# A change to a kernel

A Trainium2 kernel in Tile for eight cores. Each change is traced through the code before it is run; then its result is given, and at the end why.

## The inputs

From the reference program:

~~~python
kernel_name = 'mk_xattn_ffn_d1_seqx_r8_5b2e82'
~~~

The reference program's inputs, by name, type and shape, before any split over the cores:

~~~text
x: bfloat16 [16, 128, 128]
ctx_1024: bfloat16 [16, 128, 128]
L0_xattn_Wq: bfloat16 [128, 128]
L0_xattn_bq: bfloat16 [128]
L0_xattn_Wk: bfloat16 [128, 128]
L0_xattn_bk: bfloat16 [128]
L0_xattn_Wv: bfloat16 [128, 128]
L0_xattn_bv: bfloat16 [128]
L0_xattn_Wo: bfloat16 [128, 128]
L0_xattn_bo: bfloat16 [128]
L0_ffn_w1: bfloat16 [4, 128, 512]
L0_ffn_b1: bfloat16 [4, 512]
L0_ffn_w2: bfloat16 [4, 512, 128]
L0_ffn_b2: bfloat16 [4, 128]
L0_ffn_wr: bfloat16 [128, 4]
L0_ffn_br: bfloat16 [4]
~~~

## The kernel

This version passes the check below.

~~~python
import numpy as np
import concourse.bass as bass
import concourse.tile as tile
from concourse import mybir
from concourse.libnrt import PhysicalAddress, get_dma_mask_from_physical, logical_to_physical_core_id
BF = mybir.dt.bfloat16
F32 = mybir.dt.float32
ALU = mybir.AluOpType
ACT = mybir.ActivationFunctionType
AX = mybir.AxisListType
ET = mybir.EngineType
R8 = float(1.0 / np.sqrt(8.0))
EPS = 1e-5
def _bf16_terms(x, n):
    r = []
    for _ in range(n):
        b = np.float32(np.sqrt(max(x, 0.0)))
        b = (b.view(np.uint32) & np.uint32(0xFFFF0000)).view(np.float32)
        r.append(float(b))
        x -= float(b) ** 2
    return r
EPS3 = _bf16_terms(128 * EPS, 3)
def input_shard_spec():
    sh = (("core_a", "core_b", "hbm"), None, None)
    return {"x": sh, "ctx_1024": sh}
def _bc(ap, axis, n):
    a = ap.unsqueeze(axis)
    shape = list(a.shape)
    shape[axis] = n
    return a.broadcast_to(shape)
def kernel(tc, ins, outs):
    nc = tc.nc
    out = outs[0]
    g = lambda n: ins[n]
    with (
        tc.sbuf_pool(name="sb", bufs=1) as sb,
        tc.psum_pool(name="ps", bufs=2) as ps,
    ):
        with tc.manual_schedule(engines={ET.Activation, ET.DVE, ET.PE, ET.SP, ET.Pool}):
            o_sb = body(tc, nc, g, sb, ps)
        got = nc.dram_tensor("gathered", [8, 2, 128, 128], BF, kind="Internal")
        mark = nc.dram_tensor("mark", [1, 1], BF, kind="Internal")
        halves = [got[:, b, :, :] for b in range(2)]
        res = out[:, :, :].rearrange("(r b) s d -> b r s d", b=2)
        with tc.collective(replica_groups=[list(range(8))], shared_outs=halves, sems=2) as cc:
            for arm in tc.SwitchCoreId([ET.Pool, ET.SP]):
                rank = arm.logical % 8
                root = [logical_to_physical_core_id(arm.logical - rank + r, arm.node_id_4, trn_type="TRN2") for r in range(8)]
                to = PhysicalAddress.from_phys(root[0], node_id=arm.node_id_4)
                mask = get_dma_mask_from_physical(int(arm) % 128, root[0])
                for b in range(2):
                    cc.remote_dma(got[rank, b, :, :], o_sb[b][:], remote_sem=cc.sems[b], pid=to.pnc, routing_id=to.rid, dma_engine_mask=mask)
                if rank == 0:
                    nc.sync.dma_start(out=mark[:, :], in_=o_sb[1][0:1, 0:1])
                    for b in range(2):
                        total = sum(get_dma_mask_from_physical(p, root[0]).bit_count() for p in root)
                        cc.wait_inc(cc.sems[b], total, acquire=[halves[b]])
                        nc.sync.dma_start(out=res[b], in_=halves[b])
def body(tc, nc, g, sb, ps):
    V, S, PE, GP = nc.vector, nc.scalar, nc.tensor, nc.gpsimd
    def T(shape, name, dt=BF):
        return sb.tile(shape, dt, name=name)
    def P(tag, name, dt=F32):
        return ps.tile([128, 512 if dt == F32 else 1024], dt, name=name, tag=tag)
    def mm(o, l, r, start=False, stop=True):
        PE.matmul(o, l, r, start=start, stop=stop, skip_group_check=True)
    x_sb, c_sb = T([128, 2, 128], "x_sb"), T([128, 2, 128], "c_sb")
    wq, wk, wv, wo = (T([128, 128], n) for n in ("wq", "wk", "wv", "wo"))
    w1, w2 = T([128, 4, 512], "w1"), T([128, 4, 4, 128], "w2")
    w1r, w1c = T([128, 4, 512], "w1r"), T([128, 4, 512], "w1c")
    wr, wrr, wrd = T([128, 4], "wr"), T([128, 4], "wrr"), T([128, 4], "wrd", F32)
    wrh, wrl = T([128, 4], "wrh"), T([128, 4], "wrl")
    bqk, boc = T([128, 2], "bqk"), T([128, 1], "boc")
    bor, xb = T([128, 128], "bor"), T([128, 2, 128], "xb", F32)
    epr, bob = T([128, 4], "epr"), T([128, 128], "bob")
    b1T = T([128, 4, 4], "b1T")
    b2p, bvp = T([128, 128], "b2p"), T([128, 128], "bvp")
    D = nc.sync.dma_start
    D(out=wq[:], in_=g("L0_xattn_Wq")[:, :])
    S.dma_start(out=c_sb[:], in_=g("ctx_1024")[:, :, :].rearrange("b s d -> s b d"))
    D(out=x_sb[:], in_=g("x")[:, :, :].rearrange("b s d -> s b d"))
    S.dma_start(out=wk[:], in_=g("L0_xattn_Wk")[:, :])
    D(out=bqk[:, 1:2], in_=g("L0_xattn_bk")[:].unsqueeze(1))
    D(out=bqk[:, 0:1], in_=g("L0_xattn_bq")[:].unsqueeze(1))
    S.preload_act_table_set("natural_log_exp_and_others")
    sh = T([128, 160], "sh")
    ident = sh[:, 15:143]
    blk = T([128, 16], "blk")
    msk = T([128, 16, 16], "msk")
    kte, kto = T([128, 2, 144], "kte"), T([128, 2, 144], "kto")
    row0 = T([128, 128], "row0")
    gb, gbp = T([128, 4, 4], "gb"), T([128, 16, 4], "gbp")
    nmk = T([128, 4, 4, 4], "nmk")
    one, cen = T([128, 4], "one"), T([128, 128], "cen")
    lg = T([128, 2, 8], "lg", F32)
    mhalf, eps, ve = T([128, 1], "mhalf", F32), T([128, 1], "eps", F32), T([128, 2], "ve", F32)
    zz = T([128, 128], "zz")
    xT2 = T([128, 2, 128], "xT2")
    V.memset(zz[:], 0.0)
    V.memset(sh[:], 0.0)
    V.memset(blk[:], 1.0)
    V.memset(msk[:], 0.0)
    V.memset(eps[:], EPS)
    V.memset(kte[:], 0.0)
    V.memset(kto[:], 0.0)
    V.memset(bvp[:], 0.0)
    V.memset(row0[:], 0.0)
    V.memset(row0[0:1, :], 1.0)
    V.memset(xT2[:], 1.0)
    GP.affine_select(out=sh[:], in_=sh[:], pattern=[[-1, 160]], compare_op=ALU.not_equal, fill=1.0, base=15, channel_multiplier=1)
    GP.affine_select(out=blk[:], in_=blk[:], pattern=[[-8, 16]], compare_op=ALU.is_ge, fill=0.0, base=0, channel_multiplier=1)
    GP.affine_select(out=blk[:], in_=blk[:], pattern=[[8, 16]], compare_op=ALU.is_ge, fill=0.0, base=7, channel_multiplier=-1)
    GP.affine_select(out=msk[:], in_=msk[:], pattern=[[-1, 16], [0, 16]], compare_op=ALU.is_ge, fill=-1.0e30, base=0, channel_multiplier=1)
    GP.memset(one[:], 1.0)
    GP.memset(nmk[:], 1.0)
    GP.affine_select(out=nmk[:], in_=nmk[:], pattern=[[1, 4], [0, 4], [-1, 4]], compare_op=ALU.not_equal, fill=0.0, base=0, channel_multiplier=0)
    GP.tensor_scalar(out=cen[:], in0=ident, scalar1=-1.0 / 128, scalar2=None, op0=ALU.add)
    blkq = T([128, 16], "blkq")
    GP.tensor_scalar(out=blkq[:], in0=blk[:], scalar1=bqk[:, 0:1], scalar2=R8, op0=ALU.mult, op1=ALU.mult)
    GP.memset(mhalf[:], -0.5)
    GP.memset(wrl[:], 0.0)
    GP.memset(lg[:], -1.0e30)
    GP.memset(b2p[:], 0.0)
    GP.memset(epr[:], 0.0)
    for i, e in enumerate(EPS3):
        GP.memset(epr[0:1, i:i + 1], e)
    D(out=wv[:], in_=g("L0_xattn_Wv")[:, :])
    D(out=w1[:], in_=g("L0_ffn_w1")[:, :, :].rearrange("e d h -> d e h"))
    D(out=bvp[0:1, :], in_=g("L0_xattn_bv")[:].unsqueeze(0))
    D(out=boc[:], in_=g("L0_xattn_bo")[:].unsqueeze(1))
    D(out=bor[:], in_=g("L0_xattn_bo")[:].unsqueeze(0).broadcast_to([128, 128]))
    D(out=w1r[:], in_=g("L0_ffn_w1")[:, 127, :].unsqueeze(0).broadcast_to([128, 4, 512]))
    D(out=wo[:], in_=g("L0_xattn_Wo")[:, :])
    with nc.allow_non_contiguous_dma("2048 biases"):
        D(out=b1T[:], in_=g("L0_ffn_b1")[:, :].rearrange("e (p j) -> p e j", j=4))
    D(out=w1c[127:128, :, :], in_=g("L0_ffn_b1")[:, :].unsqueeze(0))
    D(out=w2[:], in_=g("L0_ffn_w2")[:, :, :].rearrange("e (h j) d -> h e j d", j=4))
    D(out=wr[:], in_=g("L0_ffn_wr")[:, :])
    D(out=wrr[:], in_=g("L0_ffn_wr")[127, :].unsqueeze(0).broadcast_to([128, 4]))
    D(out=wrh[127:128, :], in_=g("L0_ffn_br")[:].unsqueeze(0))
    D(out=b2p[0:4, :], in_=g("L0_ffn_b2")[:, :])
    ws = T([128, 1], "ws", F32)
    wqc = T([128, 128], "wqc")
    V.tensor_reduce(out=ws[:], in_=wq[:], axis=AX.X, op=ALU.add)
    V.scalar_tensor_tensor(out=wqc[:], in0=ws[:].broadcast_to([128, 128]), scalar=-1.0 / 128, in1=wq[:], op0=ALU.mult, op1=ALU.add)
    cT, xT = T([128, 2, 128], "cT"), T([128, 2, 128], "xT")
    wkT, wvT, wqT = (T([128, 128], n) for n in ("wkT", "wvT", "wqT"))
    woT = T([128, 2, 128], "woT")
    st1 = T([128, 2, 6], "st1", F32)
    mv1 = T([128, 2, 2], "mv1", F32)
    ln1 = T([128, 2], "ln1", F32)
    std1, rst1 = T([128, 2], "std1", F32), T([128, 2], "rst1", F32)
    dmy = P("o", "dmy")
    def warm(n, t):
        for _ in range(n):
            mm(t[:, 384:512], zz[:], zz[:], start=True)
    warm(23, dmy)
    cT_p = P("tr", "cT_p", BF)
    for b in range(2):
        PE.transpose(cT_p[:, b * 128:(b + 1) * 128], c_sb[:, b, :], ident)
    V.tensor_copy(cT[:].rearrange("p b s -> p (b s)"), cT_p[:, 0:256])
    wq_p = P("tr", "wq_p", BF)
    PE.transpose(wq_p[:, 0:128], wqc[:], ident)
    S.copy(wqT[:], wq_p[:, 0:128])
    xT_p = P("o", "xT_p", BF)
    for b in range(2):
        PE.transpose(xT_p[:, b * 128:(b + 1) * 128], x_sb[:, b, :], ident)
    V.tensor_copy(xT[:].rearrange("p b s -> p (b s)"), xT_p[:, 0:256])
    wk_p = P("o", "wk_p", BF)
    PE.transpose(wk_p[:, 0:128], wk[:], ident)
    S.copy(wkT[:], wk_p[:, 0:128])
    for b in range(2):
        V.bn_stats(out=st1[:, b, :], in_=x_sb[:, b, :])
    q_p, k_p = [P("s", "q_p0"), P("s", "q_p1")], [P("h", "k_p0e"), P("h", "k_p0o"), P("o", "k_p1")]
    qT = T([128, 2, 128], "qT")
    warm(3, q_p[0])
    mm(q_p[0][:, 0:128], wqT[:], xT[:, 0, :], start=True)
    for i in range(2):
        mm(k_p[i][:, 0:128], wkT[:], cT[:, 0, :], start=True)
    mm(k_p[2][:, 0:128], wkT[:], cT[:, 1, :], start=True)
    mm(q_p[1][:, 0:128], wqT[:], xT[:, 1, :], start=True)
    V.tensor_scalar(out=kte[:, 0, 15:143], in0=k_p[0][:, 0:128], scalar1=bqk[:, 1:2], scalar2=None, op0=ALU.add)
    for b in range(2):
        V.bn_aggr(out=mv1[:, b, :], in_=st1[:, b, :])
    S.mul(qT[:, 0, :], q_p[0][:, 0:128], R8)
    S.activation(kto[:, 0, 14:142], k_p[1][:, 0:128], ACT.Identity, bias=bqk[:, 1:2])
    pr = [T([128, 16, 128], f"pr{b}") for b in range(2)]
    sc = [None, None]
    def qk_mul(b, r, u0, n):
        base = (kte, kto)[r][:, b, 2 * u0:2 * u0 + 128]
        src = bass.AP(tensor=base.tensor, offset=base.offset, ap=[base.ap[0], [2, n], [1, 128]])
        o = pr[b][:].rearrange("p (u r) s -> p r u s", r=2)[:, r, u0:u0 + n, :]
        V.tensor_tensor(out=o, in0=_bc(qT[:, b, :], 1, n), in1=src, op=ALU.mult)
    def qk_mm(b, r, u0, n):
        if sc[b] is None:
            sc[b] = P("s", f"sc{b}")
        for u in range(u0, u0 + n):
            w = 2 * u + r
            mm(sc[b][:, w * 16:w * 16 + 16], pr[b][:, w, :], blk[:], start=(w == 0), stop=False)
    dg = T([128, 2, 128], "dg")
    kb = T([128, 32], "kb")
    kbw = T([128, 2, 256], "kbw")
    v = T([128, 2, 128], "v")
    def w1_sub(eng, e):
        eng.tensor_tensor(out=w1c[0:127, e, :], in0=w1[0:127, e, :], in1=w1r[0:127, e, :], op=ALU.subtract)
    def wr_sub():
        GP.tensor_tensor(out=wrd[0:127, :], in0=wr[0:127, :], in1=wrr[0:127, :], op=ALU.subtract)
        GP.tensor_copy(wrh[0:127, :], wrd[0:127, :])
        GP.tensor_tensor(out=wrl[0:127, :], in0=wrd[0:127, :], in1=wrh[0:127, :], op=ALU.subtract)
    qk_mul(0, 0, 0, 8)
    qk_mul(0, 1, 0, 4)
    qk_mul(0, 1, 4, 4)
    kb_p, kbw_p = [None, None], [None, None]
    def kb_mm(b):
        kb_p[b] = P("tr", f"kb_p{b}")
        mm(kb_p[b][:, 0:16], kte[:, b, 15:143], blkq[:], start=True)
        S.copy(kb[:, b * 16:(b + 1) * 16], kb_p[b][:, 0:16])
    def kbw_seed(b):
        kbw_p[b] = P("h", f"kbw_p{b}")
        mm(kbw_p[b][:, 0:256], ident, msk[:].rearrange("p w c -> p (w c)"), start=True, stop=False)
    def kbw_mm(b):
        for w in range(16):
            mm(kbw_p[b][:, w * 16:(w + 1) * 16], sh[:, w:w + 128], kb[:, b * 16:(b + 1) * 16], stop=(w == 15))
    def kbw_ev(b):
        S.copy(kbw[:, b, :], kbw_p[b][:, 0:256])
    def fill(n, t):
        for _ in range(n):
            mm(t[:, 384:512], zz[:], zz[:])
    kb_mm(0)
    kbw_seed(0)
    kbw_seed(1)
    S.activation(kte[:, 1, 15:143], k_p[2][:, 0:128], ACT.Identity, bias=bqk[:, 1:2])
    S.mul(qT[:, 1, :], q_p[1][:, 0:128], R8)
    fill(4, kbw_p[1])
    kbw_mm(0)
    S.activation(ln1[:], mv1[:, :, 1], ACT.Ln, bias=eps[:])
    S.activation(std1[:], ln1[:], ACT.Exp, scale=0.5)
    V.tensor_scalar(out=dg[:, 0, :], in0=ident, scalar1=std1[:, 0:1], scalar2=None, op0=ALU.mult)
    GP.tensor_scalar(out=dg[:, 1, :], in0=ident, scalar1=std1[:, 1:2], scalar2=None, op0=ALU.mult)
    kbw_ev(0)
    qk_mul(1, 0, 0, 8)
    qk_mm(0, 0, 0, 8)
    kb_mm(1)
    fill(4, kbw_p[1])
    S.activation(kto[:, 1, 14:142], k_p[2][:, 0:128], ACT.Identity, bias=bqk[:, 1:2])
    S.activation(rst1[:], ln1[:], ACT.Exp, scale=-0.5)
    qk_mm(0, 1, 0, 4)
    wv_p = P("o", "wv_p", BF)
    PE.transpose(wv_p[:, 0:128], wv[:], ident)
    S.copy(wvT[:].rearrange("p (d h) -> p h d", d=8), wv_p[:, 0:128].rearrange("p (h d) -> p h d", d=8))
    qk_mm(0, 1, 4, 4)
    mm(sc[0][:, 0:256], dg[:, 0, :], kbw[:, 0, :], stop=False)
    kbw_mm(1)
    S.activation(bob[:], zz[:], ACT.Identity, bias=boc[:])
    kbw_ev(1)
    nm = T([128, 2, 16], "nm")
    a = [T([128, 16, 16], f"a{b}") for b in range(2)]
    ash = [T([128, 16, 16], f"ash{b}") for b in range(2)]
    def maxes(b):
        V.tensor_reduce(out=nm[:, b, :], in_=sc[b][:, 0:256].rearrange("p (w h) -> p h w", w=16), axis=AX.X, op=ALU.max, negate=True)
        mm(sc[b][:, 0:256], ident, _bc(nm[:, b, :], 1, 16))
        S.activation(a[b][:].rearrange("p w h -> p (w h)"), sc[b][:, 0:256], ACT.Exp, scale=rst1[:, b:b + 1])
    def shifts(b):
        for h in range(2):
            ap_ = P("tr", f"ash_p{b}{h}")
            for w in range(8 * h, 8 * h + 8):
                c = (w - 8 * h) * 16
                mm(ap_[:, c:c + 16], sh[:, 30 - w:158 - w], a[b][:, w, :], start=(c == 0), stop=(c == 112))
            S.copy(ash[b][:, 8 * h:8 * h + 8, :].rearrange("p w h -> p (w h)"), ap_[:, 0:128])
    sm_p = [None]
    def sums(b):
        if sm_p[0] is None:
            sm_p[0] = P("h", "sm_p")
        for w in range(16):
            mm(sm_p[0][:, b * 16:(b + 1) * 16], ident, a[b][:, w, :], start=(w == 0), stop=(w == 15))
    v_p = P("o", "v_p")
    for b in range(2):
        mm(v_p[:, b * 128:(b + 1) * 128], row0[:], bvp[:].rearrange("o (h d) -> o d h", d=8), start=(b == 0), stop=False)
    for b in range(2):
        mm(v_p[:, b * 128:(b + 1) * 128], cT[:, b, :], wvT[:])
    fill(4, v_p)
    maxes(0)
    S.copy(v[:].rearrange("p b c -> p (b c)"), v_p[:, 0:256])
    qk_mm(1, 0, 0, 8)
    qk_mul(1, 1, 0, 8)
    w1_sub(V, 3)
    qk_mm(1, 1, 0, 4)
    qk_mm(1, 1, 4, 4)
    mm(sc[1][:, 0:256], dg[:, 1, :], kbw[:, 1, :], stop=False)
    GP.tensor_tensor(out=xb[:], in0=x_sb[:], in1=_bc(bor[:], 1, 2), op=ALU.add)
    wop = T([128, 128], "wop")
    GP.tensor_copy(wop[:].rearrange("o (d h) -> o d h", d=8), wo[:].rearrange("o (h d) -> o d h", d=8))
    w1_sub(GP, 0)
    w1_sub(GP, 1)
    wr_sub()
    w1_sub(GP, 2)
    shifts(0)
    wo_p = P("o", "wo_p")
    mm(wo_p[:, 0:128], wop[:], ident, start=True)
    mm(wo_p[:, 128:256], wop[:], cen[:])
    S.copy(woT[:].rearrange("p c d -> p (c d)"), wo_p[:, 0:256])
    maxes(1)
    sums(0)
    pv = [T([128, 16, 128], f"pv{b}") for b in range(2)]
    o_p = [None, None]
    def av(b, w0, n):
        V.tensor_tensor(
            out=pv[b][:, w0:w0 + n, :].rearrange("p w (d h) -> p w d h", h=16),
            in0=_bc(v[:, b, :].rearrange("p (d h) -> p d h", h=16), 1, n),
            in1=_bc(ash[b][:, w0:w0 + n, :], 2, 8), op=ALU.mult)
    def av_mm(b, w0, n):
        if o_p[b] is None:
            o_p[b] = P("o", f"o_p{b}")
        for w in range(w0, w0 + n):
            mm(o_p[b][:, 0:128], pv[b][:, w, :], sh[:, w:w + 128], start=(w == 0), stop=(w == 15))
    r16, rc = T([128, 2, 16], "r16", F32), T([128, 2, 128], "rc")
    rT = T([128, 2, 128], "rT", F32)
    oT = T([128, 2, 128], "oT")
    x2_p, x2T_p = [None, None], [None, None]
    sq, rst2 = T([128, 131], "sq"), T([128, 2], "rst2")
    x2, x2T = T([128, 2, 128], "x2", F32), T([128, 2, 128], "x2T", F32)
    def recip(b):
        V.reciprocal(r16[:, b, :], sm_p[0][:, b * 16:(b + 1) * 16])
    def rc_bc(b):
        V.tensor_copy(rc[:, b, :].rearrange("p (d h) -> p d h", h=16), _bc(r16[:, b, :], 1, 8))
    def r_tr(b, ev):
        t = P("tr", f"rT_p{b}")
        mm(t[:, 0:128], rc[:, b, :], ident, start=True)
        ev(rT[:, b, :], t[:, 0:128])
    def norm(b):
        V.tensor_tensor(out=oT[:, b, :], in0=o_p[b][:, 0:128], in1=rT[:, b, :], op=ALU.mult)
    def x2c_seed(b):
        t = x2_p[b] = P("s", f"x2_p{b}")
        mm(t[:, 0:128], xT[:, b, :], cen[:], start=True, stop=False)
        mm(t[:, 0:128], bob[:], cen[:], stop=False)
        mm(t[:, 128:131], row0[:], epr[:, 0:3], stop=False)
    def x2T_seed(b):
        t = x2T_p[b] = P("tr", f"x2T_p{b}")
        mm(t[:, 0:128], cen[:], xT[:, b, :], start=True, stop=False)
        mm(t[:, 0:128], cen[:], bob[:], stop=False)
    def x2c_mm(b):
        mm(x2_p[b][:, 0:128], oT[:, b, :], woT[:, 1, :])
        mm(x2T_p[b][:, 0:128], woT[:, 1, :], oT[:, b, :])
    def ln2_stats(b):
        S.activation(sq[:], x2_p[b][:, 0:131], ACT.Square, scale=float(1.0 / np.sqrt(128.0)), accum_out=ve[:, b:b + 1])
        GP.tensor_tensor(out=rst2[:, b:b + 1], in0=ve[:, b:b + 1], in1=mhalf[:], op=ALU.pow)
    def x2T_ev(b):
        V.tensor_copy(x2T[:, b, :], x2T_p[b][:, 0:128])
    rb_p = [None, None]
    def x2_mm(b, tag):
        t = rb_p[b] = P(tag, f"rb_p{b}")
        mm(t[:, 128:256], oT[:, b, :], woT[:, 0, :], start=True)
    def ln2_norm(b):
        mm(rb_p[b][:, 0:128], rst2[:, b:b + 1].broadcast_to([128, 128]), ident)
        V.tensor_tensor(out=xT2[0:127, b, :], in0=rb_p[b][0:127, 0:128], in1=x2T[0:127, b, :], op=ALU.mult)
    def x2_add(b):
        V.tensor_tensor(out=x2[:, b, :], in0=rb_p[b][:, 128:256], in1=xb[:, b, :], op=ALU.add)
    RT = T([128, 4], "RT")
    top, hs = T([128, 2, 8], "top", F32), T([128, 2], "hs", F32)
    th, gt = T([128, 2, 4], "th", F32), T([128, 2, 4], "gt", F32)
    def router_mm(b):
        l_p = P("tr", f"l_p{b}")
        mm(l_p[:, 0:4], xT2[:, b, :], wrh[:], start=True, stop=False)
        mm(l_p[:, 0:4], xT2[:, b, :], wrl[:])
        return l_p
    def router(b):
        V.max(out=top[:, b, :], in_=lg[:, b, :])
        V.tensor_scalar(out=hs[:, b:b + 1], in0=top[:, b, 0:1], scalar1=top[:, b, 1:2], scalar2=-0.5, op0=ALU.add, op1=ALU.mult)
    def gates(b):
        S.activation(th[:, b, :], lg[:, b, 0:4], ACT.Tanh, bias=hs[:, b:b + 1])
        V.tensor_scalar(out=th[:, b, :], in0=th[:, b, :], scalar1=1.0, scalar2=0.5, op0=ALU.add, op1=ALU.mult)
        V.scalar_tensor_tensor(out=gt[:, b, :], in0=lg[:, b, 0:4], scalar=top[:, b, 1:2], in1=th[:, b, :], op0=ALU.is_ge, op1=ALU.mult)
    yv = {}
    hT = [[T([128, 512], f"hT{b}{e}") for e in range(4)] for b in range(2)]
    acc = T([128, 2, 128], "acc", F32)
    o_sb = [T([128, 128], f"o_sb{b}") for b in range(2)]
    w1j = w1c[:].rearrange("d e (p j) -> d e j p", j=4)
    h_ps = {}
    def gelu(b, e):
        S.activation(hT[b][e][:], h_ps[b, e][:], ACT.Gelu)
    def hw1(b, e, tag, act=True):
        h_p = h_ps[b, e] = P(tag, f"h{b}{e}")
        for j in range(4):
            mm(h_p[:, j * 128:(j + 1) * 128], w1j[:, e, j, :], xT2[:, b, :], start=(j == 0), stop=(j == 3))
        if act:
            gelu(b, e)
    def yseed(b, es, tag):
        t = P(tag, f"y_p{b}{es[0]}")
        for k, e in enumerate(es):
            yv[b, e] = t[:, k * 128:(k + 1) * 128]
            mm(yv[b, e], RT[:, e:e + 1].broadcast_to([128, 128]), ident, start=(k == 0), stop=False)
    def yw2(b, e):
        for j in range(4):
            mm(yv[b, e], hT[b][e][:, j * 128:(j + 1) * 128], w2[:, e, j, :], stop=(j == 3))
    def combine(b, e):
        V.scalar_tensor_tensor(
            out=o_sb[b][:] if e == 3 else acc[:, b, :], in0=yv[b, e], scalar=gt[:, b, e:e + 1],
            in1=x2[:, b, :] if e == 0 else acc[:, b, :], op0=ALU.mult, op1=ALU.add)
    av(0, 0, 4)
    av(0, 4, 4)
    recip(0)
    av(0, 8, 4)
    rc_bc(0)
    av(0, 12, 4)
    av_mm(0, 0, 4)
    shifts(1)
    S.preload_act_table(ACT.Gelu)
    S.activation(gb[:], b1T[:], ACT.Gelu)
    av_mm(0, 4, 4)
    r_tr(0, V.tensor_copy)
    av_mm(0, 8, 4)
    x2c_seed(0)
    av(1, 0, 4)
    av_mm(0, 12, 4)
    norm(0)
    x2T_seed(0)
    sums(1)
    x2c_mm(0)
    ln2_stats(0)
    av(1, 4, 4)
    av(1, 8, 4)
    recip(1)
    x2T_ev(0)
    V.tensor_tensor(out=gbp[:], in0=_bc(gb[:].rearrange("p e j -> p (e j)"), 2, 4), in1=nmk[:].rearrange("p e j f -> p (e j) f"), op=ALU.mult)
    rc_bc(1)
    av_mm(1, 0, 8)
    av_mm(1, 8, 4)
    x2_mm(0, "h")
    av(1, 12, 4)
    ln2_norm(0)
    r_tr(1, S.copy)
    c_p = P("o", "c_p")
    mm(c_p[:, 0:4], b2p[:], one[:], start=True, stop=False)
    for k in range(16):
        mm(c_p[:, 0:4], w2[:, k // 4, k % 4, :], gbp[:, k, :], stop=(k == 15))
    av_mm(1, 12, 4)
    x2_add(0)
    hw1(0, 0, "h")
    x2c_seed(1)
    x2T_seed(1)
    norm(1)
    hw1(0, 1, "h", False)
    V.tensor_copy(RT[:], c_p[:, 0:4])
    x2c_mm(1)
    ln2_stats(1)
    gelu(0, 1)
    x2T_ev(1)
    l0 = router_mm(0)
    V.tensor_copy(lg[:, 0, 0:4], l0[:, 0:4])
    router(0)
    hw1(0, 2, "s")
    yseed(0, (0, 1), "o")
    hw1(0, 3, "h", False)
    x2_mm(1, "tr")
    yw2(0, 0)
    yseed(0, (2, 3), "tr")
    ln2_norm(1)
    x2_add(1)
    gates(0)
    gelu(0, 3)
    yw2(0, 1)
    hw1(1, 0, "h")
    combine(0, 0)
    l1 = router_mm(1)
    V.tensor_copy(lg[:, 1, 0:4], l1[:, 0:4])
    router(1)
    hw1(1, 1, "s")
    yw2(0, 2)
    combine(0, 1)
    hw1(1, 2, "h", False)
    gates(1)
    gelu(1, 2)
    yw2(0, 3)
    combine(0, 2)
    combine(0, 3)
    yseed(1, (0, 1), "o")
    yw2(1, 0)
    hw1(1, 3, "h")
    yw2(1, 1)
    yseed(1, (2,), "s")
    yseed(1, (3,), "h")
    combine(1, 0)
    combine(1, 1)
    yw2(1, 2)
    combine(1, 2)
    yw2(1, 3)
    combine(1, 3)
    return o_sb
~~~

## The check

Each version is built for the chip and then run in the instruction-level simulator with its race detector on. The run must end, and the outputs must be finite and agree with the reference within bounds. A version can fail by a data race, a semaphore race, a deadlock, NaN or inf, wrong values, a read of memory that it has not written, or a refusal by the build. The simulator fills memory that was never written with NaN and refuses most reads of bytes that still belong to an earlier tile. Tile gives a tile its slot at its first write; tiles of one tag take their slots in the order in which the code first writes them, while other ready work may be reordered; a deadlock over slots is found when the kernel is built.

## Change 1, to the kernel above

~~~diff
--- before.py
+++ after.py
@@ -349,9 +349,9 @@
     rb_p = [None, None]
     def x2_mm(b, tag):
         t = rb_p[b] = P(tag, f"rb_p{b}")
-        mm(t[:, 128:256], oT[:, b, :], woT[:, 0, :], start=True)
+        mm(t[:, 128:256], oT[:, b, :], woT[:, 0, :], start=True, stop=False)
     def ln2_norm(b):
-        mm(rb_p[b][:, 0:128], rst2[:, b:b + 1].broadcast_to([128, 128]), ident)
+        mm(rb_p[b][:, 0:128], rst2[:, b:b + 1].broadcast_to([128, 128]), ident, stop=False)
         V.tensor_tensor(out=xT2[0:127, b, :], in0=rb_p[b][0:127, 0:128], in1=x2T[0:127, b, :], op=ALU.mult)
     def x2_add(b):
         V.tensor_tensor(out=x2[:, b, :], in0=rb_p[b][:, 128:256], in1=xb[:, b, :], op=ALU.add)
@@ -359,9 +359,9 @@
     top, hs = T([128, 2, 8], "top", F32), T([128, 2], "hs", F32)
     th, gt = T([128, 2, 4], "th", F32), T([128, 2, 4], "gt", F32)
     def router_mm(b):
-        l_p = P("tr", f"l_p{b}")
-        mm(l_p[:, 0:4], xT2[:, b, :], wrh[:], start=True, stop=False)
-        mm(l_p[:, 0:4], xT2[:, b, :], wrl[:])
+        l_p = rb_p[b][:, 256:260]
+        mm(l_p, xT2[:, b, :], wrh[:], stop=False)
+        mm(l_p, xT2[:, b, :], wrl[:])
         return l_p
     def router(b):
         V.max(out=top[:, b, :], in_=lg[:, b, :])
@@ -420,61 +420,62 @@
     av(1, 4, 4)
     av(1, 8, 4)
     recip(1)
+    V.tensor_tensor(out=gbp[:], in0=_bc(gb[:].rearrange("p e j -> p (e j)"), 2, 4), in1=nmk[:].rearrange("p e j f -> p (e j) f"), op=ALU.mult)
     x2T_ev(0)
-    V.tensor_tensor(out=gbp[:], in0=_bc(gb[:].rearrange("p e j -> p (e j)"), 2, 4), in1=nmk[:].rearrange("p e j f -> p (e j) f"), op=ALU.mult)
     rc_bc(1)
     av_mm(1, 0, 8)
     av_mm(1, 8, 4)
     x2_mm(0, "h")
+    x2c_seed(1)
     av(1, 12, 4)
     ln2_norm(0)
     r_tr(1, S.copy)
     c_p = P("o", "c_p")
     mm(c_p[:, 0:4], b2p[:], one[:], start=True, stop=False)
-    for k in range(16):
+    for k in range(8):
+        mm(c_p[:, 0:4], w2[:, k // 4, k % 4, :], gbp[:, k, :], stop=False)
+    av_mm(1, 12, 4)
+    l0 = router_mm(0)
+    hw1(0, 0, "h")
+    x2_add(0)
+    V.tensor_copy(lg[:, 0, 0:4], l0)
+    norm(1)
+    for k in range(8, 16):
         mm(c_p[:, 0:4], w2[:, k // 4, k % 4, :], gbp[:, k, :], stop=(k == 15))
-    av_mm(1, 12, 4)
-    x2_add(0)
-    hw1(0, 0, "h")
-    x2c_seed(1)
     x2T_seed(1)
-    norm(1)
-    hw1(0, 1, "h", False)
-    V.tensor_copy(RT[:], c_p[:, 0:4])
     x2c_mm(1)
     ln2_stats(1)
+    router(0)
+    V.tensor_copy(RT[:], c_p[:, 0:4])
+    x2T_ev(1)
+    hw1(0, 1, "h", False)
+    gates(0)
     gelu(0, 1)
-    x2T_ev(1)
-    l0 = router_mm(0)
-    V.tensor_copy(lg[:, 0, 0:4], l0[:, 0:4])
-    router(0)
     hw1(0, 2, "s")
     yseed(0, (0, 1), "o")
-    hw1(0, 3, "h", False)
+    hw1(0, 3, "h")
+    yw2(0, 0)
     x2_mm(1, "tr")
-    yw2(0, 0)
+    ln2_norm(1)
     yseed(0, (2, 3), "tr")
-    ln2_norm(1)
+    yw2(0, 1)
+    l1 = router_mm(1)
+    combine(0, 0)
+    V.tensor_copy(lg[:, 1, 0:4], l1)
     x2_add(1)
-    gates(0)
-    gelu(0, 3)
-    yw2(0, 1)
     hw1(1, 0, "h")
-    combine(0, 0)
-    l1 = router_mm(1)
-    V.tensor_copy(lg[:, 1, 0:4], l1[:, 0:4])
     router(1)
-    hw1(1, 1, "s")
+    hw1(1, 1, "s", False)
+    gates(1)
+    gelu(1, 1)
     yw2(0, 2)
     combine(0, 1)
-    hw1(1, 2, "h", False)
-    gates(1)
-    gelu(1, 2)
+    hw1(1, 2, "h")
     yw2(0, 3)
     combine(0, 2)
-    combine(0, 3)
     yseed(1, (0, 1), "o")
     yw2(1, 0)
+    combine(0, 3)
     hw1(1, 3, "h")
     yw2(1, 1)
     yseed(1, (2,), "s")
~~~

### Trace

1. The diff in order.
 - `x2_mm` and `ln2_norm` take `stop=False`, in the bank of `rb_p{b}`.
 - `router_mm` loses its own tag "tr" tile. It writes `rb_p[b][:, 256:260]` with no start, and `l0`/`l1` are now access patterns rather than tiles.
 - `gbp` goes before `x2T_ev(0)` on the Vector engine.
 - `x2c_seed(1)` (tag "s") goes right after `x2_mm(0, "h")`.
 - The `c_p` loop is split into k 0..7 and 8..15, with `av_mm(1, 12, 4)`, `router_mm(0)` and `hw1(0, 0, "h")` between them.
 - `x2_add`, `norm(1)`, `router`, `gates`, the `RT` copy, `x2T_ev(1)`, `gelu`, `yw2`, `yseed` and `combine` are reordered. `hw1(0, 3)`, `hw1(1, 1)` and `hw1(1, 2)` change their `act` argument.

2. Written bits in the `rb_p0` bank. Is the router's first matmul, without start, adding to stale data?
 - `mm(t[:, 128:256], ..., start=True)` comes first. Its output covers 128 partitions, so it clears the bits of the whole 2 KiB bank on all four quadrants and sets only columns 128..255; the Trainium skill's PSUM page states this zero region.
 - `ln2_norm` writes columns 0..127, whose bits are clear, so it overwrites.
 - `wrh` at columns 256..259 finds clear bits and overwrites; `wrl` then finds them set and adds. That is the intended sum of two terms.
 - No other start falls in this bank while the tile lives. The columns end at 260 of 512, inside the bank. `rb_p1` on tag "tr" runs the same way.

3. Does `stop=False` leave data that Vector must not read? The same PSUM page says `last_mm` behaves as 0x0, so the sums are in place either way. The helper `mm` passes `skip_group_check=True`, so group bookkeeping is off. The last matmul into the bank, `wrl`, still carries stop.

4. Collisions in the shared bank. Can PE write columns 256..259 while Vector reads columns 0..255?
 - For b=0, `router_mm(0)` reads `xT2[:, 0, :]`, which the multiply in `ln2_norm(0)` writes while reading `rb_p0`. The matmul therefore waits for that multiply.
 - `x2_add(0)` and the copy `lg[:, 0, 0:4], l0` stand after `router_mm(0)` in the code. Tile orders same-bank pairs of two engines within a tensor, so they wait for the matmuls.
 - For b=1, `ln2_norm(1)`, `router_mm(1)`, the `lg` copy and `x2_add(1)` follow the same order. No unordered pair remains.

5. Slots on tag "h", two of them, in first-write order: kbw_p0, kbw_p1, sm_p, rb_p0, h00, h01, h03, h10, h12, h13, y_p13.
 - h00 takes sm_p's slot, freed by `recip(1)`, which precedes `rc_bc(1)` on Vector.
 - h01 takes rb_p0's slot and needs `x2_add(0)` and the `l0` copy. Both need only `router_mm(0)`, which is earlier on PE than `hw1(0, 1)`.
 - h03 needs `gelu(0, 0)`, h10 needs `gelu(0, 1)`, h12 needs `gelu(0, 3)`, h13 needs `gelu(1, 0)`, and y_p13 needs `gelu(1, 2)`.
 - `gelu(0, 1)` stands behind `gates(0)`'s Tanh on the Scalar queue. Tanh needs `router(0)`, so nothing later on PE. No cycle here.

6. Slots on "s": sc0, sc1, x2_p0, x2_p1, h02, h11, y_p12. Does the early `x2c_seed(1)` wait on something behind it?
 - x2_p1 takes sc1's slot, whose last reader is the Exp of `maxes(1)`. `sums(1)`, earlier on PE, already needs that Exp's `a[1]`.
 - h02 needs `ln2_stats(0)`; h11 needs `ln2_stats(1)`, fed by `x2c_mm(1)` much earlier on PE. y_p12 needs `gelu(0, 2)`.
 - The seed's operands `xT`, `bob`, `cen`, `row0` and `epr` were all written early. Its start opens the bank, and `x2c_mm(1)` adds later.

7. Slots on "tr": rT_p0, x2T_p0, rT_p1, x2T_p1, rb_p1, y_p02. The two router tiles are gone.
 - x2T_p1 needs `x2T_ev(0)`, now behind `gbp`. `gbp` needs `gb` from Scalar, issued right after the `shifts(1)` copies, and those rest on earlier PE work.
 - rb_p1 needs the Scalar copy of rT_p1.
 - y_p02 needs `x2T_ev(1)`, which stands behind `router(0)` and the `RT` copy on Vector. `RT` needs k=15 of `c_p`, earlier on PE than `yseed`. This closes as well.

8. Slots on "o": o_p0, o_p1, c_p, y_p00, y_p10. c_p needs `norm(0)`; y_p00 needs `norm(1)`; y_p10 needs the `RT` copy. `norm(1)` needs `av_mm(1, 12, 4)` and rT, both before it on PE. The copy of `l0` ahead of it on Vector needs `router_mm(0)`, which depends on `ln2_norm(0)` only.

9. The split `c_p` sum: the seed carries start, k=0..7 add with stop false, k=8..15 add, and k=15 stops. The products in between go to o_p1, rb_p0 and h00, which are other banks, so no start clears c_p's bits. All 16 terms arrive before `RT` is copied.

10. Do moved readers meet data not yet written?
 - `router(0)` follows the `lg[:, 0, 0:4]` copy; `gates(0)` follows `router(0)`.
 - `combine(0, 0)` follows `gates(0)`, `x2_add(0)` and `yw2(0, 0)`.
 - `yseed(0, (0, 1))` follows the `RT` copy.
 - `hw1(1, 0)` and `router_mm(1)` follow `ln2_norm(1)`.
 - `combine(1, 0)` follows `gates(1)` and `x2_add(1)`.
 - `combine(0, 3)` reads `acc` after `combine(0, 2)` and writes `o_sb[0]`; b=1 uses its own half of `acc`.

11. Is each gelu called exactly once?
 - b=0: e=0, 2 and 3 inside `hw1`, e=1 explicitly.
 - b=1: e=0, 2 and 3 inside `hw1`, e=1 explicitly.
 - Each comes before its `yw2`: `yw2(1, 1)` follows `gelu(1, 1)`, and `yw2(0, 3)` follows `hw1(0, 3)`. All eight `hT` tiles are written.

12. Engine orders taken together.
 - PE waits on Vector at `router_mm(0)` (the multiply), `x2c_mm(1)` (`norm(1)`) and `yseed` (`RT`).
 - Vector ahead of each of these waits only for earlier PE work, for Scalar's rT copy, or for the Pool power op after `ln2_stats`.
 - `ln2_stats(1)` on Scalar stands behind `gelu(0, 0)`, which needs `hw1(0, 0)`, earlier on PE. No circle forms.

13. Weighing. No fault is found. The riskiest new access is the router's sum in columns 256..259 of `rb_p`, written without start. The `start=True` in `x2_mm` closes it for values, and the read of `xT2` plus bank ordering closes it for collisions. The forecast is a pass, with some doubt left for ordering inside the builder.

Verdict before the run: it passes the check (chance of passing: 90 in 100).

### Result

The version passed the check.

## Why change 1 passed

A near version deadlocked:

~~~text
concourse.bass_interp.DeadlockException: Deadlock detected!
Tile l_p1_672 (needed by I-673, InstMatmult from kernel.py::66) is waiting for a slot of tag 'tr' of pool 'ps' (bufs=2); all of that tag's slots are held by rb_p1_661, y_p02_665.
If the tiles on a line above must be live at the same time, raise bufs= for their tag or give some of them another tag.
Core 0, ins I-674, InstMatmult from kernel.py::66 deadlocked waiting for instruction I-673, InstMatmult from kernel.py::66 to start in instruction I-674
Core 0, ins I-676, InstTensorCopy from kernel.py::464 deadlocked waiting for instruction I-674, InstMatmult from kernel.py::66 to complete in instruction I-676
[cut]
~~~

From that version to this one:

~~~diff
--- before.py
+++ after.py
@@ -350,7 +350,7 @@
     def x2_mm(b, tag):
         t = rb_p[b] = P(tag, f"rb_p{b}")
-        mm(t[:, 128:256], oT[:, b, :], woT[:, 0, :], start=True)
+        mm(t[:, 128:256], oT[:, b, :], woT[:, 0, :], start=True, stop=False)
     def ln2_norm(b):
-        mm(rb_p[b][:, 0:128], rst2[:, b:b + 1].broadcast_to([128, 128]), ident)
+        mm(rb_p[b][:, 0:128], rst2[:, b:b + 1].broadcast_to([128, 128]), ident, stop=False)
         V.tensor_tensor(out=xT2[0:127, b, :], in0=rb_p[b][0:127, 0:128], in1=x2T[0:127, b, :], op=ALU.mult)
     def x2_add(b):
@@ -360,7 +360,7 @@
     th, gt = T([128, 2, 4], "th", F32), T([128, 2, 4], "gt", F32)
     def router_mm(b):
-        l_p = P("tr", f"l_p{b}")
-        mm(l_p[:, 0:4], xT2[:, b, :], wrh[:], start=True, stop=False)
-        mm(l_p[:, 0:4], xT2[:, b, :], wrl[:])
+        l_p = rb_p[b][:, 256:260]
+        mm(l_p, xT2[:, b, :], wrh[:], stop=False)
+        mm(l_p, xT2[:, b, :], wrl[:])
         return l_p
     def router(b):
@@ -439,5 +439,5 @@
     hw1(0, 0, "h")
     x2_add(0)
-    V.tensor_copy(lg[:, 0, 0:4], l0[:, 0:4])
+    V.tensor_copy(lg[:, 0, 0:4], l0)
     norm(1)
     for k in range(8, 16):
@@ -462,5 +462,5 @@
     l1 = router_mm(1)
     combine(0, 0)
-    V.tensor_copy(lg[:, 1, 0:4], l1[:, 0:4])
+    V.tensor_copy(lg[:, 1, 0:4], l1)
     x2_add(1)
     hw1(1, 0, "h")
~~~

The easiest place to break is the router's storage. `l_p = rb_p[b][:, 256:260]` takes no slot. The near version has `l_p = P("tr", f"l_p{b}")`, a third live tile on a tag with two slots, and its message says `l_p1_672` waits while `rb_p1_661` and `y_p02_665` hold them.

Neither holder can leave. `rb_p1` is last read by `x2_add(1)`, behind `V.tensor_copy(lg[:, 1, 0:4], l1...)` on Vector; that copy (I-676, at line 464) waits for I-674, the `wrl` matmul behind I-673. `y_p02` needs `yw2(0, 2)`, behind `router_mm(1)` on PE. The message and the code's order decide this.

In the kernel before change 1 `rb_p1`, `y_p02` and `l_p1` came in the same order on the tag, but `x2_add(1)` preceded `router_mm(1)`, so `rb_p1` could be freed.

Sharing the bank gives right sums because `x2_mm` keeps `start=True`: it clears the whole bank's bits, so the first router matmul overwrites columns 256..259 and `wrl` adds (the Trainium skill's PSUM page).

The trace in hindsight. The forecast was right. Step 7 ("The two router tiles are gone") with step 2 decided it.

False words:
- Step 4, "follow the same order": for b=0 `x2_add(0)` precedes the `l0` copy; for b=1 it follows.
- Step 5, "in first-write order": `k_p0e` and `k_p0o` come first. "Both need only `router_mm(0)`": `x2_add(0)` also reads `xb` from Pool.
- Step 8, "depends on `ln2_norm(0)` only": it also reads `wrh` and `wrl`, and follows `av_mm(1, 12, 4)` on PE.
- Step 12, "waits only for": `gbp` waits for `gb`, a Scalar Gelu, and `x2_add(0)` for Pool's `xb`; the power op's `rst2` is read by PE, not by Vector. Its list of PE's waits on Vector also leaves out the `c_p` products, which read `gbp`, and slot waits such as h01's.

None changes the result. The pass settles step 13's doubt about builder ordering in the simulator; the chip is not run.

To carry over. When reads of a PSUM tile are moved behind a matmul that takes a new slot of the same tag, list the tag's live tiles and check that one holder's last reader does not wait for that matmul.
